# A change to a kernel

A Trainium2 kernel in raw Bass. Each change is traced through the code before it is run; then its result is given, and at the end why.

## The inputs

The reference program's inputs, by name, type and shape:

~~~text
L0_attn_u: float32 [8, 512, 128]
L0_attn_dt: float32 [64]
L0_attn_A: float32 [64]
L0_attn_Bmat: float32 [128, 64]
L0_attn_C: float32 [64, 128]
L0_attn_D: float32 [128]
L0_attn_norm_w: float32 [128]
L0_ffn_w_red: float32 [128, 16]
L0_ffn_wg: float32 [8, 16]
L0_ffn_W1: float32 [8, 128, 256]
L0_ffn_b1: float32 [8, 256]
L0_ffn_W2: float32 [8, 256, 128]
L0_ffn_b2: float32 [8, 128]
L0_c: float32 [8, 128]
L0_wmod: float32 [128, 768]
L1_attn_Wq: float32 [1024, 128]
L1_attn_Wk: float32 [1024, 128]
L1_attn_Wv: float32 [1024, 128]
L1_attn_Wlr: float32 [32, 128]
L1_attn_Wbeta: float32 [32, 128]
L1_attn_Wo: float32 [128, 1024]
L1_attn_W_in_init: float32 [1, 64, 16, 64]
L1_attn_W_out_init: float32 [1, 64, 16, 64]
L1_ffn_Wg: float32 [128, 8]
L1_ffn_W1: float32 [8, 128, 512]
L1_ffn_b1: float32 [8, 512]
L1_ffn_W2: float32 [8, 512, 128]
L1_ffn_b2: float32 [8, 128]
L1_c: float32 [8, 128]
L1_wmod: float32 [128, 768]
~~~

## The kernel

This version passes the check below. Parts that the changes do not touch are left out, as marked.

~~~python
from contextlib import ExitStack
import concourse.bass as bass
from concourse import mybir
ALU = mybir.AluOpType
ACT = mybir.ActivationFunctionType
AX_X = mybir.AxisListType.X
F32 = mybir.dt.float32
BF16 = mybir.dt.bfloat16
I32 = mybir.dt.int32
ds = bass.ds
P = 128
B, L, C = 8, 512, 128
BP = B // 2
CH = 64
NC = L // CH
T = BP * NC
W8 = NC * C
S = 64
E = 8
F0 = 256
F1 = 512
CAP = 256
H, D = 16, 64
HP = H // 2
HD = H * D
TILES0 = T + E
GRP = 4
ACT_TILES = 5
FRONT_NORMS = ((0, 0), (0, 1), (0, 2), (0, 3), (1, 0), (1, 1), (1, 2), (1, 3))
LN_EPS, RMS_EPS = 1e-5, 1e-6
BASE_LR, BASE_WD = 0.001, 0.9
SA, CA, GA, SB, CB, GB = range(6)
class Chain:
    def __init__(self, eng, sem):
        self.eng, self.sem, self.base, self.k = eng, sem, 0, 0
    def link(self, ins):
        ins.then_inc(self.sem, 1)
        self.k += 1
        self.eng.wait_ge(self.sem, self.base + self.k)
    def enter(self, i, per):
        self.outer, self.per = self.base + self.k, per
        self.base, self.k = self.outer + i * per, 0
    def step(self):
        assert self.k == self.per, (self.k, self.per)
        self.base, self.k = self.outer, 0
    def leave(self, n):
        if self.k:
            self.step()
        self.base = self.outer + n * self.per
def program(nc, A):
    ctx = ExitStack()
    with ctx:
        def sb(name, shape, dt=F32):
            return ctx.enter_context(nc.sbuf_tensor(name, shape, dt))
        def sem(name):
            return ctx.enter_context(nc.semaphore(name))
        x_sb = sb("x_sb", [P, T * C])
        mod = [sb(f"mod{l}", [P, BP * 6 * C]) for l in range(2)]
        ident = sb("ident", [P, P])
        ones_f = sb("ones_f", [P, P])
        hT = sb("hT", [P, (T + 1) * P])
        w_qkv = sb("w_qkv", [P, 3 * HD])
        w_o = sb("w_o", [P, HP * C])
        small = sb("small", [P, 512])
        masks = sb("masks", [P, 4 * P], BF16)
        before, before_own, all_ones, own_ones = (masks[:, n * P:(n + 1) * P] for n in range(4))
        iota_b = sb("iota_b", [P, CAP], BF16)
        consts = sb("consts", [P, 128])
        iota_t, first_w, edges, tile_no = (consts[:, a:b] for a, b in ((0, 40), (40, 48), (56, 88), (88, 120)))
        part_no, batch_bit = consts[:, 120:121], consts[:, 121:122]
        arena = sb("arena", [P, 31744])
        def view(at, n, dt=F32):
            v = arena[:, at:at + n]
            return v if dt is F32 else v.bitcast(dt)
        sums, var, rstd = small[:, 0:T], small[:, 32:32 + T], small[:, 64:64 + T]
        ln_eps, rms_eps = small[:, 96:97], small[:, 97:98]
        dt2, a2, dts, decay = (small[:, 98 + n:99 + n] for n in range(4))
        dt_terms = small[:, 102:106]
        mod_cols = [small[:, 448 + 32 * l:480 + 32 * l] for l in range(2)]
        psum = ctx.enter_context(nc.psum_tensor("psum", [P, 4096], F32))
        ps = [psum[:, 1024 * i:1024 * (i + 1)] for i in (0, 2, 1, 3)]
        xc = view(0, T * C)
        xn = [[view(2048 * k + 1024 * u, W8) for u in range(2)] for k in range(2)]
        h_rows = [view(4096 + 1024 * u, W8) for u in range(2)]
        sq = view(6144, W8)
        rms, ups = ([view(7168 + 1024 * k + L * u, L) for u in range(2)] for k in range(2))
        stats = view(9216, 6 * T)
        xs = [view(9472 + 1024 * u, W8) for u in range(2)]
        a_bc = view(11520, L)
        spread = view(12032, 3 * T)
        states = [view(19712 + L * u, L) for u in range(2)]
        nb, bmat, normw = view(20736, S), view(20800, S), view(20864, 1)
        cmat, d_bc = view(20880, C), view(23024, C)
        c_gated, d_gated = ([view(21008 + 512 * k + C * bp, C) for bp in range(BP)] for k in range(2))
        gate_sign, gate_size = (view(22032 + 496 * n, 496) for n in range(2))
        ct, cth = view(23408, 16), view(23424, 16)
        st = [view(28672 + 512 * l, 512) for l in range(2)]
        wm = [view(29696 + 768 * l, 768) for l in range(2)]
        w1a, w2a, b1a, b2a = view(12288, E * F0), view(14336, E * F0), view(16384, E * F0), view(18432, E * C)
        logits, shifted, e_exp, pick, onehot, cum, rank = (view(19456 + 256 * n, T * E) for n in range(7))
        onehot_b = view(21504, T * E // 2, BF16)
        n_cmp = view(21632, 320)
        tile_hot = view(21952, T * 40)
# ... lines 104 to 139 left out
        h_dram = [nc.dram_tensor(f"h_rows{f}", (B * L, C), F32, kind="Internal").ap() for f in range(2)]
        o_dram = nc.dram_tensor("o_rows", (TILES0 * P, C), F32, kind="Internal").ap()
        y_dram = nc.dram_tensor("y_rows", (P + 2 * B * L, C), F32, kind="Internal").ap()
        group_stats, group_mv, group_rstd, group_bias = (small[:, a:b] for a, b in ((0, 24), (24, 32), (32, 36), (36, 40)))
        qk = [view(2048 * u, 2048) for u in range(2)]
        th = [view(4096 + 1024 * u, 1024) for u in range(2)]
# ... lines 146 to 157 left out
        w_out = [view(24576 + 2048 * bp, 1024) for bp in range(BP)]
        y_gated = small[:, 128:256]
        z_max = small[:, 256:288]
        z_sum, z_rec = ([small[:, 288 + 64 * k + 32 * u:320 + 64 * k + 32 * u] for u in range(2)] for k in range(2))
        s_sum = small[:, 416:432]
        phase_end, passed = sem("phase_end"), sem("passed")
        x_in = [sem(f"x_in{bp}") for bp in range(BP)]
# ... lines 165 to 172 left out
        ln_scaled, h_ready = sem("ln_scaled"), sem("h_ready")
        a0_exp, a0_par, a0_sq, a0_up, a0_rms, a0_rec, a0_scaled, a0_scan, a0_spread, a0_y, a0_gates, a0_shifted, a0_added = (
            sem("a0_" + n) for n in ("exp", "par", "sq", "up", "rms", "rec", "scaled", "scan", "spread", "y", "gates", "shifted", "added"))
        a1_w, wlb_in = sem("a1_w"), sem("wlb_in")
# ... lines 177 to 205 left out
        def tiles(ap, i, n=NC):
            return ap[:, ds(i * (n * C), n * C)].rearrange("p (t c) -> p t c", c=C)
        def mod_of(l, bp, j):
            return mod[l][:, ds(bp * (6 * C) + j * C, C)]
        def over_tiles(ap, n=NC):
            return ap.unsqueeze(1).to_broadcast([P, n, C])
        def finish(eng, n):
            eng.drain().then_inc(phase_end, 1)
            eng.wait_ge(phase_end, 5 * n)
        def after(eng, sem, n):
            if n > 0:
                eng.wait_ge(sem, n)
        def tile_of(t):
            return t % BP * NC + t // BP
        def slot(r, j):
            return 4 * (j // 2) + 2 * r + j % 2
        def apart(eng):
            eng.sem_inc(passed, 1)
        def experts_of(eng, g):
            four = eng.value_load(t_exp_i[0:1, ds(g, 1)], min_val=0, max_val=E ** GRP - 1)
            return [((four >> (3 * t)) & (E - 1)).with_bounds(min_val=0, max_val=E - 1) for t in range(GRP)]
        @block.sync
        def _(sp):
            col = lambda v: v.rearrange("(a b) -> a b", b=1)
            row = lambda v: v.rearrange("(a b) -> a b", a=1)
            def load_x(bp):
                for be in range(2):
                    sp.dma_start(x_sb[be * CH:(be + 1) * CH, bp * W8:(bp + 1) * W8].rearrange("p (t c) -> p t c", c=C),
                                 A["L0_attn_u"][2 * bp + be].rearrange("(t p) c -> p t c", p=CH)).then_inc(x_in[bp], 16)
# ... lines 235 to 245 left out
            for be in range(2):
                sp.dma_start(cmat[be * S:be * S + S], A["L0_attn_C"]).then_inc(a0_in, 16)
            sp.dma_start(d_bc, row(A["L0_attn_D"]).to_broadcast([P, C])).then_inc(a0_in, 16)
            load_x(2)
            sp.dma_start(wg_s[0:E, :], A["L0_ffn_wg"]).then_inc(gw, 16)
# ... lines 251 to 254 left out
            sp.dma_start(w2a.rearrange("r (e j c) -> r e j c", e=E, j=2),
                         A["L0_ffn_W2"].rearrange("e (j r) c -> r e j c", r=P)).then_inc(f0_w, 16)
            sp.dma_start(b1a, A["L0_ffn_b1"].rearrange("(a e) f -> a (e f)", a=1).to_broadcast([P, E * F0])).then_inc(f0_w, 16)
            sp.dma_start(b2a, A["L0_ffn_b2"].rearrange("(a e) f -> a (e f)", a=1).to_broadcast([P, E * C])).then_inc(f0_w, 16)
            for n, w in enumerate(("Wq", "Wk", "Wv")):
                sp.dma_start(w_qkv[:, n * HD:(n + 1) * HD], A[f"L1_attn_{w}T"]).then_inc(a1_w, 16)
# ... lines 261 to 265 left out
            def load_w_in(bp):
                for be in range(2):
                    half = slice(be * 512, be * 512 + 512)
                    for r in range(2):
                        sp.dma_start(w_in[bp][r * D:(r + 1) * D, half].rearrange("d (p c) -> d p c", c=D),
                                     A["W_inT"].rearrange("(p r) d c -> r d p c", r=2)[r]).then_inc(w_set, 16)
# ... lines 272 to 306 left out
            for n in range(2 * BP):
                r0 = P + n * NC * P
                sp.dma_start(y_dram[r0:r0 + NC * P, :].rearrange("(t p) c -> p t c", p=P),
                             hT[:, T * P:(T + 1) * P].unsqueeze(1).to_broadcast([P, NC, C])).then_inc(y_zeroed, 16)
            finish(sp, 4)
            sp.dma_start(wg1, A["L1_ffn_Wg"]).then_inc(gw, 16)
            sp.dma_start(b1t, A["L1_b1_cols"]).then_inc(f1_b, 16)
            sp.dma_start(b2b, A["L1_ffn_b2"].rearrange("(a e) f -> a (e f)", a=1).to_broadcast([P, E * C])).then_inc(f1_b, 16)
            def expert_weights(e, u):
                sp.dma_start(w1s[u], A["L1_ffn_W1"].rearrange("e c f -> (e c) f")[ds(e * C, C), :]).then_inc(f1_w[u], 16)
# ... lines 317 to 327 left out
                    e = i * 2 + u
                    sp.wait_ge(h_mm, e + (TILES0 - 1))
                    expert_weights(e, u)
            finish(sp, 6)
            for bp in range(BP):
                for k in range(2):
                    r0 = P + k * B * L + bp * NC * P
                    sp.dma_start(back1[:, (2 * bp + k) * W8:(2 * bp + k + 1) * W8].rearrange("p (t c) -> p t c", c=C),
                                 y_dram[r0:r0 + NC * P, :].rearrange("(t p) c -> p t c", p=P)).then_inc(y_in[bp], 16)
            for b in range(B):
                bp, be = divmod(b, 2)
                sp.wait_ge(x_final, bp + 1)
                sp.dma_start(A["out"][b].rearrange("(t p) c -> p t c", p=CH),
                             x_sb[be * CH:(be + 1) * CH, bp * W8:(bp + 1) * W8].rearrange("p (t c) -> p t c", c=C)
                             ).then_inc(out_sem, 16)
            finish(sp, 7)
            sp.wait_ge(out_sem, 16 * B)
        @block.gpsimd
        def _(pool):
            chain = Chain(pool, pool_step)
            chain.link(pool.memset(ident[:, :], 0.0))
            chain.link(pool.memset(ones_f[:, :], 1.0))
            chain.link(pool.memset(ln_eps, LN_EPS))
            chain.link(pool.memset(rms_eps, RMS_EPS))
            chain.link(pool.memset(hT[:, T * P:(T + 1) * P], 0.0))
            chain.link(pool.affine_select(out=ident[:, :], in_=ident[:, :], compare_op=ALU.not_equal, fill=1.0, base=0,
                               pattern=[[-1, P]], channel_multiplier=1))
            chain.link(pool.memset(masks[:, :], 1.0))
            chain.link(pool.memset(part_no, 0.0))
            chain.link(pool.affine_select(out=masks[:, 0:2 * P].rearrange("q (k p) -> q k p", k=2), in_=masks[:, 0:2 * P].rearrange("q (k p) -> q k p", k=2),
                               compare_op=ALU.is_gt, fill=0.0, base=0, pattern=[[0, 2], [1, P]], channel_multiplier=-1))
            chain.link(pool.memset(before_own[0:CH, CH:P], 0.0))
            chain.link(pool.memset(own_ones[0:CH, CH:P], 0.0))
            chain.link(pool.memset(own_ones[CH:P, 0:CH], 0.0))
            imprecise = dict(allow_small_or_imprecise_dtypes=True)
            chain.link(pool.iota(iota_b[:, :], pattern=[[1, CAP]], base=0, channel_multiplier=0, **imprecise))
            chain.link(pool.iota(iota_t, pattern=[[1, 40]], base=0, channel_multiplier=0, **imprecise))
            chain.link(pool.iota(first_w, pattern=[[-1, E]], base=E, channel_multiplier=0, **imprecise))
            chain.link(pool.iota(edges, pattern=[[P, T]], base=0, channel_multiplier=0, **imprecise))
            chain.link(pool.iota(tile_no, pattern=[[1, T]], base=0, channel_multiplier=0, **imprecise))
            chain.link(pool.iota(part_no, pattern=[[0, 1]], base=0, channel_multiplier=1, **imprecise))
            chain.link(pool.memset(batch_bit[0:CH], 0.0))
            chain.link(pool.memset(batch_bit[CH:P], 1.0))
            pool.sem_inc(consts_made, 1)
            for u in range(2):
                chain.link(pool.memset(xs[u], 0.0))
                pool.sem_inc(o_stored[u], 16)
            pool.sem_inc(consts_made, 1)
            for k, bp in FRONT_NORMS:
                pool.wait_ge(fr_rates[k], bp + 1)
                after(pool, fr_turned[k], bp - 1)
                for t in range(ACT_TILES, NC):
                    n = bp * NC + t
                    last = pool.tensor_scalar(xn[k][bp % 2][:, t * C:(t + 1) * C], x_sb[:, n * C:(n + 1) * C],
                                              rstd[:, n:n + 1], sums[:, n:n + 1], ALU.mult, ALU.add)
                last.then_inc(fr_normed_too[k], 1)
            finish(pool, 1)
            def add_shift(l, j):
                with pool.Fori(0, BP) as bp:
                    pool.wait_ge(ln_scaled, bp + 1)
                    pool.tensor_tensor(tiles(xc, bp), tiles(xc, bp), over_tiles(mod_of(l, bp, j)), ALU.add).then_inc(h_ready, 1)
            def rows_of(table, n):
                return bass.IndirectOffsetOnAxis(ap=table[:, n:n + 1], axis=0)
            def gather_back(n):
                c, bp = divmod(n, BP)
                after(pool, group_taken, c - 1)
                apart(pool)
                pool.indirect_dma_start(back[c % 2][:, bp * C:(bp + 1) * C], None, o_dram[:, :], rows_of(slot_i, bp * NC + c),
                                        bounds_check=TILES0 * P - 1, oob_is_err=False).then_inc(back_in[c % 2], 16)
            finish(pool, 2)
            for u in range(2):
                pool.wait_ge(h_stored[u], 32)
            for g in range(TILES0 // GRP):
                u = g % 2
                pool.wait_ge(x_turned, g + 1)
                apart(pool)
                for t in range(GRP):
                    pool.indirect_dma_start(gx[u][:, t * C:(t + 1) * C], None, h_dram[0][:, :], rows_of(ids_i, g * GRP + t),
                                            bounds_check=B * L - 1, oob_is_err=False).then_inc(gathered[u], 16)
            finish(pool, 3)
            pool.tensor_copy(eye[0:D, :], ident[0:D, 0:D])
# ... lines 409 to 413 left out
            def decay(w, k, t, done):
                w4 = w[t % BP].rearrange("r (b p c) -> r b p c", b=2, c=D)
                d4 = wd[:, tile_of(t) * 32:tile_of(t) * 32 + 32].rearrange("r (b k p) -> r k b p", b=2, k=2)[:, k]
                pool.tensor_tensor(w4, w4, d4.unsqueeze(3).to_broadcast([P, 2, HP, D]), ALU.mult).then_inc(done, 1)
            def decay_out(t):
                pool.wait_ge(pe_ow, t + 1)
                after(pool, wout_new, t - 3)
                decay(w_out, 1, t, wout_dec)
            def decay_in(t):
                pool.wait_ge(pe_z, 2 * t + 2)
                after(pool, win_new, t - 3)
                decay(w_in, 0, t, win_dec)
            def rate(x, k, t, done):
                x3 = x.rearrange("r (h d) -> r h d", d=D)
                pool.tensor_tensor(x3, x3, lr[:, tile_of(t) * 32 + k * H:tile_of(t) * 32 + k * H + H].unsqueeze(2).to_broadcast([P, H, D]),
                                   ALU.mult).then_inc(done, 1)
            def scale_v(t):
                pool.wait_ge(vtok_out, t + 1)
                pool.wait_ge(group_rates, t // BP + 1)
                rate(v_tok[t % 2], 1, t, v_scaled)
            def scale_k(t):
                pool.wait_ge(ktok_out, t + 1)
                rate(k_tok, 0, t, k_scaled)
            def normalise_p(t, k, done):
                pool.wait_ge(z_summed, t + 1)
                z4 = zs[t % 2].rearrange("r (s k b n) -> r s k b n", s=8, k=2, b=2)[:, :, k]
                r3 = z_rec[t % 2].rearrange("r (s k b) -> r s k b", s=8, k=2)[:, :, k]
                pool.tensor_tensor(z4, z4, r3.unsqueeze(3).to_broadcast([P, 8, 2, CH]), ALU.mult).then_inc(done, 1)
            def make_g(t):
                pool.wait_ge(am_done, t + 1)
                pool.tensor_tensor(g_tok, g_tok, p_tok, ALU.mult).then_inc(g_done, 1)
            def add_y(t):
                pool.wait_ge(y_scaled, t + 1)
                x = x_sb[:, tile_of(t) * C:(tile_of(t) + 1) * C]
                pool.tensor_tensor(x, x, y_gated, ALU.add).then_inc(x_added, 1)
# ... lines 449 to 471 left out
            def fetch_rows(e):
                pool.wait_ge(x_turned, e + (TILES0 // GRP + 1))
                apart(pool)
                for t in range(2):
                    pool.indirect_dma_start(gx1[e % 2][:, t * C:(t + 1) * C], None, h_dram[1][:, :], rows_of(ids_i, e + E * t),
                                            bounds_check=B * L - 1, oob_is_err=False).then_inc(gathered[e % 2], 16)
            def scatter_rows(e, t):
                pool.indirect_dma_start(y_dram[:, :], rows_of(ids_i, e + (2 * E + E * t)), o1_st[e % 2][:, t * C:(t + 1) * C], None,
                                        bounds_check=P + 2 * B * L - 1, oob_is_err=False).then_inc(y_scattered[e % 2], 16)
# ... lines 481 to 502 left out
        def _(act):
            act.wait_ge(c_in, 32)
            act.activation(cth, ct, ACT.Tanh, scale=0.5).then_inc(cond_tanh, 1)
            act.wait_ge(dt_in, 64)
            act.activation(dt_terms[:, 0:1], dt2, ACT.Exp, scale=-1.0).then_inc(a0_exp, 1)
            act.wait_ge(a0_par, 1)
            act.activation(decay, dt_terms[:, 3:4], ACT.Exp, scale=-1.0).then_inc(a0_exp, 1)
            act.wait_ge(consts_made, 1)
            def root(k, bp):
                a, b = bp * NC, (bp + 1) * NC
                act.wait_ge(fr_var[k], bp + 1)
                act.activation(rstd[:, a:b], var[:, a:b], ACT.Sqrt, bias=ln_eps, scale=1.0 / C).then_inc(fr_std[k], 1)
            def norm(k, bp):
                act.wait_ge(fr_rates[k], bp + 1)
                after(act, fr_turned[k], bp - 1)
                for t in range(ACT_TILES):
                    n = bp * NC + t
                    last = act.activation(xn[k][bp % 2][:, t * C:(t + 1) * C], x_sb[:, n * C:(n + 1) * C], ACT.Identity,
                                          scale=rstd[:, n:n + 1], bias=sums[:, n:n + 1])
                last.then_inc(fr_normed[k], 1)
            def columns_out(l):
                act.wait_ge(mod_mm, 1 + (2 * BP + 1) * l)
                act.activation(mod_cols[l], ps[1][:, 0:32], ACT.Copy).then_inc(mod_out, 1)
            def modulation_out(l, bp):
                act.wait_ge(mod_mm, 2 + BP * l + bp)
                act.activation(mod[l][:, bp * 6 * C:(bp + 1) * 6 * C], ps[(2 if l == 0 else 0) + bp % 2][:, 0:6 * C], ACT.Copy
                               ).then_inc(mod_out, 1)
            def first_hT(bp):
                act.wait_ge(cols_set, 1)
                act.wait_ge(fr_turned[0], bp + 1)
                for be in range(2):
                    b = 2 * bp + be
                    last = act.activation(hT[:, bp * W8 + be * L:bp * W8 + (be + 1) * L], ps[bp % 2][:, be * L:(be + 1) * L], ACT.Identity,
                                          scale=mod_cols[0][:, b:b + 1], bias=mod_cols[0][:, B + b:B + b + 1])
                last.then_inc(fr_hT[0], 1)
                after(act, a0_up, bp)
                for be in range(2):
                    b = 2 * bp + be
                    last = act.activation(sq[:, be * L:(be + 1) * L], ps[bp % 2][:, be * L:(be + 1) * L], ACT.Square,
                                          scale=mod_cols[0][:, b:b + 1], bias=mod_cols[0][:, B + b:B + b + 1])
                last.then_inc(a0_sq, 1)
            def rms_root(bp):
                act.wait_ge(a0_up, bp + 1)
                after(act, a0_scaled, bp - 1)
                act.activation(rms[bp % 2], ps[2][:, L:2 * L], ACT.Sqrt, bias=rms_eps, scale=1.0 / C).then_inc(a0_rms, 1)
            def spread_states(bp):
                u = bp % 2
                act.wait_ge(a0_scan, bp + 1)
                after(act, a0_y, bp - 1)
                for be in range(2):
                    half = slice(be * S, be * S + S)
                    last = act.activation(xs[u][half, :].rearrange("r (t e n) -> r t e n", e=2, n=CH)[:, :, be, :],
                                          states[u][half, :].rearrange("r (t n) -> r t n", n=CH), ACT.Copy)
                last.then_inc(a0_spread, 1)
            def second_hT(bp):
                act.wait_ge(fr_turned[1], bp + 1)
                for be in range(2):
                    b = 2 * bp + be
                    last = act.activation(hT[:, bp * W8:(bp + 1) * W8].rearrange("c (t e n) -> c e t n", e=2, n=CH)[:, be],
                                          ps[0][:, be * L:(be + 1) * L].rearrange("c (t n) -> c t n", n=CH), ACT.Identity,
                                          scale=mod_cols[0][:, 2 * B + b:2 * B + b + 1], bias=mod_cols[0][:, 3 * B + b:3 * B + b + 1])
                last.then_inc(fr_hT[1], 1)
            def rows_back(bp):
                act.wait_ge(fr_back, bp + 1)
                after(act, h_stored[bp % 2], 16 * (bp // 2))
                act.activation(h_rows[bp % 2].rearrange("p (t r c) -> p r t c", r=2, c=C // 2),
                               ps[1].rearrange("p (r t c) -> p r t c", r=2, c=C // 2), ACT.Copy).then_inc(fr_rows, 1)
            columns_out(0)
            root(0, 0)
# ... lines 572 to 581 left out
            act.wait_ge(gw, 33)
            act.activation(wg_n[0:E, 0:1], wg_t[0:E, 0:1], ACT.Sqrt).then_inc(gw, 1)
            root(0, 2)
            norm(0, 2)
# ... lines 586 to 620 left out
            def normalise():
                act.wait_ge(fr_var[0], BP + 1)
                act.activation(rstd, var, ACT.Sqrt, bias=ln_eps, scale=1.0 / C).then_inc(fr_std[0], 1)
                act.wait_ge(fr_rates[0], BP + 1)
                with act.Fori(0, BP) as bp:
                    for t in range(ACT_TILES):
                        last = act.activation(xc[:, ds(bp * W8 + t * C, C)], x_sb[:, ds(bp * W8 + t * C, C)], ACT.Identity,
                                              scale=rstd[:, ds(bp * NC + t, 1)], bias=sums[:, ds(bp * NC + t, 1)])
                    last.then_inc(fr_normed[0], 1)
            def out_of_turn():
                with act.Fori(0, 2) as i:
                    for u in range(2):
                        bp = i * 2 + u
                        act.wait_ge(fr_turned[0], bp + (BP + 1))
                        act.activation(hT[:, ds(bp * W8, W8)], ps[u][:, :], ACT.Copy).then_inc(fr_hT[0], 1)
# ... lines 636 to 640 left out
            def group_root(c):
                act.wait_ge(group_var, c + 1)
                after(act, group_normed, c)
                act.activation(group_rstd, group_mv.rearrange("p (b k) -> p b k", k=2)[:, :, 1], ACT.Sqrt, bias=ln_eps).then_inc(group_std, 1)
            def group_norm(c):
                act.wait_ge(group_rated, c + 1)
                after(act, group_turned, c)
                for bp in range(BP):
                    t = bp * NC + c
                    last = act.activation(group_x[:, bp * C:(bp + 1) * C], x_sb[:, t * C:(t + 1) * C], ACT.Identity,
                                          scale=group_rstd[:, bp:bp + 1], bias=group_bias[:, bp:bp + 1])
                last.then_inc(group_normed, 1)
            def group_hT_out(c):
                act.wait_ge(group_turned, c + 1)
                for b in range(B):
                    bp, be = divmod(b, 2)
                    at = (bp * NC + c) * P + be * CH
                    last = act.activation(hT[:, at:at + CH], ps[1][:, 512 + b * CH:512 + (b + 1) * CH], ACT.Identity,
                                          scale=mod_cols[1][:, b:b + 1], bias=mod_cols[1][:, B + b:B + b + 1])
                last.then_inc(group_hT, 1)
            def group_tanh_of(c):
                act.wait_ge(group_tok, c + 1)
                after(act, group_summed, c)
                act.activation(t_tok, ps[1 if c else 0][:, 512:768], ACT.Tanh, scale=0.5).then_inc(group_tanh, 1)
            def v_out(t):
                act.wait_ge(pe_pv, t + 1)
                after(act, pe_a, t - 1)
                act.activation(vT[t % 2], ps[0], ACT.Copy).then_inc(vT_out, 1)
            def v_tok_out(t):
                act.wait_ge(pe_vt, t + 1)
                after(act, pe_gout, t - 1)
                act.activation(by_pairs(v_tok[t % 2]), by_halves(ps[1]), ACT.Copy).then_inc(vtok_out, 1)
            def q_tanh(t):
                act.wait_ge(pe_pq, t + 1)
                after(act, silu_q, t)
                act.activation(th[0], ps[1], ACT.Tanh, scale=0.5).then_inc(tanh_q, 1)
            def k_tanh(t):
                act.wait_ge(pe_pk, t + 1)
                after(act, silu_k, t)
                act.activation(th[1], ps[3], ACT.Tanh, scale=0.5).then_inc(tanh_k, 1)
            def exponentials(t, jh):
                z = zs[t % 2][:, jh * 1024:(jh + 1) * 1024]
                act.wait_ge(z_centered, 2 * t + jh + 1)
                act.activation(z, z, ACT.Exp, scale=0.5).then_inc(z_exp, 1)
            def p_tok_out(t):
                act.wait_ge(pe_pt, t + 1)
                after(act, g_done, t)
                after(act, pe_gout, t)
                act.activation(by_pairs(p_tok), by_halves(ps[3]), ACT.Copy).then_inc(ptok_out, 1)
            def k_tok_out(t):
                act.wait_ge(pe_kt, t + 1)
                after(act, pe_gin, t)
                act.activation(by_pairs(k_tok), by_halves(ps[2]), ACT.Copy).then_inc(ktok_out, 1)
            def by_pairs(x):
                return x.rearrange("r (p k d) -> r k p d", k=2, d=D)
            def by_halves(x):
                return x.rearrange("r (k p d) -> r k p d", k=2, d=D)
            def w_outT_out(t):
                act.wait_ge(pe_wt, t + 1)
                after(act, pe_a, t)
                act.activation(w_outT, ps[2], ACT.Copy).then_inc(woutT_out, 1)
            def oT_of(t):
                act.wait_ge(pe_ow, t + 1)
                after(act, pe_y, t)
                act.activation(oT, ps[0], ACT.Copy).then_inc(oT_out, 1)
# ... lines 706 to 748 left out
            with act.Fori(0, E // 2) as i:
                for u in range(2):
                    e = i * 2 + u
                    act.wait_ge(h_mm, e + (TILES0 + 1))
                    for j in range(4):
                        last = act.activation(hg1[u][:, j * 256:(j + 1) * 256], ps[1 + u][:, j * 256:(j + 1) * 256],
                                              ACT.Gelu_apprx_tanh, bias=b1t[:, ds(e * 4 + j, 1)])
                    last.then_inc(hg_ready, 1)
            finish(act, 6)
            for bp in range(BP):
                act.wait_ge(y_in[bp], 32)
                for t in range(NC):
                    at = (2 * bp + 1) * W8 + t * C
                    last = act.activation(back1[:, at:at + C], back1[:, at:at + C], ACT.Copy,
                                          scale=wk[:, T + bp * NC + t:T + bp * NC + t + 1])
                last.then_inc(y_second, 1)
            finish(act, 7)
        @block.vector
        def _(dve):
# ... lines 768 to 776 left out
                last.then_inc(fr_measured[k], 1)
                dve.wait_ge(fr_measured[k], bp + 1)
                s3 = stats.rearrange("p (t s) -> p s t", s=6)[:, :, a:b]
                diff, both = spread[:, T + a:T + b], spread[:, 2 * T + a:2 * T + b]
                dve.tensor_tensor(sums[:, a:b], s3[:, 1, :], s3[:, 4, :], ALU.add)
                dve.tensor_tensor(both, s3[:, 2, :], s3[:, 5, :], ALU.add)
                chain.link(dve.tensor_tensor(diff, s3[:, 1, :], s3[:, 4, :], ALU.subtract))
                chain.link(dve.tensor_tensor(diff, diff, diff, ALU.mult))
                dve.scalar_tensor_tensor(var[:, a:b], diff, C / 4.0, both, ALU.mult, ALU.add).then_inc(fr_var[k], 1)
            def rates(k, bp):
                a, b = bp * NC, (bp + 1) * NC
                dve.wait_ge(fr_std[k], bp + 1)
                chain.link(dve.reciprocal(rstd[:, a:b], rstd[:, a:b]))
                dve.scalar_tensor_tensor(sums[:, a:b], sums[:, a:b], -0.5, rstd[:, a:b], ALU.mult, ALU.mult).then_inc(fr_rates[k], 1)
            def hold_gate(l, j):
                g = mod[l][:, :].rearrange("p (b j c) -> p b j c", j=6, c=C)[:, :, j, :]
                for half in (slice(0, 2), slice(2, 4)):
                    h = g[:, half]
                    t3, t4 = (x[:, 0:2 * C].rearrange("p (b c) -> p b c", c=C) for x in (gate_sign, gate_size))
                    chain.link(dve.tensor_scalar(t3, h, 0.0, 2.0, ALU.is_ge, ALU.mult))
                    chain.link(dve.scalar_tensor_tensor(t4, h, -1.0, h, ALU.mult, ALU.max))
                    chain.link(dve.tensor_scalar(t4, t4, 0.25, None, ALU.max))
                    chain.link(dve.scalar_tensor_tensor(h, t3, -1.0, t4, ALU.add, ALU.mult))
            def scale_up(bp):
                dve.wait_ge(a0_rms, bp + 1)
                dve.reciprocal(rms[bp % 2], rms[bp % 2]).then_inc(a0_rec, 1)
                dve.wait_ge(a0_rec, bp + 1)
                after(dve, a0_scan, bp - 1)
                dve.tensor_tensor(ups[bp % 2], ps[2][:, 0:L], rms[bp % 2], ALU.mult).then_inc(a0_scaled, 1)
            def scan(bp):
                u = bp % 2
                dve.wait_ge(a0_scaled, bp + 1)
                after(dve, a0_spread, bp - 1)
                dve.tensor_tensor_scan(states[u], a_bc, ups[u], 0.0, ALU.mult, ALU.add).then_inc(a0_scan, 1)
            def add_d(bp):
                dve.wait_ge(fr_normed[0], bp + 1)
                dve.wait_ge(fr_normed_too[0], bp + 1)
                dve.tensor_tensor(tiles(x_sb, bp), tiles(x_sb, bp), over_tiles(d_gated[bp]), ALU.add).then_inc(a0_shifted, 1)
            def add_y0(bp):
                dve.wait_ge(a0_y, bp + 1)
                dve.wait_ge(a0_shifted, bp + 1)
                dve.tensor_tensor(tiles(x_sb, bp), tiles(x_sb, bp), ps[3][:, :].rearrange("p (t c) -> p t c", c=C), ALU.add
                                  ).then_inc(a0_added, 1)
            measure(0, 0)
            dve.wait_ge(cond_tanh, 1)
            chain.link(dve.scalar_tensor_tensor(cth, cth, 1.0, ct, ALU.add, ALU.mult))
            for l in range(2):
                dve.tensor_scalar(st[l].rearrange("k (b n) -> k b n", n=CH),
                                  cth[:, 8 * l:8 * l + 8].unsqueeze(2).to_broadcast([P, B, CH]), 0.5, None, ALU.mult
                                  ).then_inc(cond_spread, 1)
            dve.wait_ge(a0_exp, 1)
            chain.link(dve.tensor_scalar(dt_terms[:, 1:2], dt_terms[:, 0:1], 1.0, None, ALU.add))
            chain.link(dve.reciprocal(dts, dt_terms[:, 1:2]))
            chain.link(dve.scalar_tensor_tensor(dt_terms[:, 2:3], a2, -1.0, a2, ALU.mult, ALU.max))
            dve.tensor_tensor(dt_terms[:, 3:4], dt_terms[:, 2:3], dts, ALU.mult).then_inc(a0_par, 1)
# ... lines 832 to 838 left out
            dve.wait_ge(a0_exp, 2)
            chain.link(dve.tensor_copy(a_bc, decay.to_broadcast([P, L])))
            chain.link(dve.tensor_scalar(cmat, cmat, dts, None, ALU.mult))
            rates(0, 1)
# ... lines 843 to 856 left out
            chain.link(dve.tensor_scalar(wg_t[0:E, 1:2], wg_n[0:E, 0:1], 1e-4, None, ALU.max))
            chain.link(dve.reciprocal(wg_t[0:E, 2:3], wg_t[0:E, 1:2]))
            dve.tensor_scalar(wg_n[0:E, :], wg_s[0:E, :], wg_t[0:E, 2:3], None, ALU.mult).then_inc(gw, 1)
            add_d(0)
# ... lines 861 to 888 left out
            def logits_out(f, dst):
                dve.wait_ge(lg_mm, f + 1)
                at = 0 if f else L
                dve.tensor_copy(dst, ps[2][:, at:at + T * E]).then_inc(lg_out, 1)
            te = lambda ap: ap.rearrange("p (t e) -> p t e", e=E)
            over_e = lambda ap: ap.unsqueeze(2).to_broadcast([P, ap.shape[1], E])
            over_t = lambda ap, n=T: ap.unsqueeze(1).to_broadcast([P, n, ap.shape[1]])
            logits_out(0, logits)
            finish(dve, 1)
# ... lines 898 to 941 left out
            dve.tensor_tensor(r3[:, :, 0, :], t3, tile_no.unsqueeze(2).to_broadcast([P, T, 40]), ALU.mult)
            dve.tensor_scalar(r3[:, :, 1, :], t3, part_no, None, ALU.mult).then_inc(rhs_ready, 1)
            with dve.Fori(0, T // 8) as i:
                dve.tensor_tensor(r_hot[:, ds(i * (8 * P), 8 * P)].rearrange("p (t s) -> p t s", s=P), over_t(iota_b[:, 0:P], 8),
                                  row_f[:, ds(i * 8, 8)].unsqueeze(2).to_broadcast([P, 8, P]), ALU.is_equal).then_inc(hot_made, 1)
            dve.wait_ge(ids_mm, 1)
            chain.link(dve.tensor_copy(id_f, ps[2][:, 0:80]))
# ... lines 949 to 960 left out
            def add_bias1(g):
                of = experts_of(dve, g)
                for t, e in enumerate(of):
                    dve.wait_ge(h_mm, g * GRP + (t // 2 * 2 + 2))
                    dve.tensor_tensor(hb[:, t * F0:(t + 1) * F0], ps[1][:, t * F0:(t + 1) * F0], b1a[:, ds(e * F0, F0)],
                                      ALU.add).then_inc(hb_ready, 1)
            def turned_out(g):
                dve.wait_ge(hg_turned, g + 1)
                dve.tensor_copy(hgT, ps[2][:, :]).then_inc(hgT_ready, 1)
            def add_bias2(g, u, n):
                of = experts_of(dve, g)
                dve.wait_ge(o_stored[u], n * 16 + 16)
                dve.wait_ge(o_mm, g * GRP + GRP)
                for t, e in enumerate(of):
                    dve.tensor_tensor(o_st[u][:, t * C:(t + 1) * C], ps[3][:, t * C:(t + 1) * C], b2a[:, ds(e * C, C)],
                                      ALU.add).then_inc(o_ready, 1)
            def rows_out(g):
                dve.wait_ge(x_turned, g + 3)
                dve.tensor_copy(xg, ps[0][:, 0:GRP * C]).then_inc(xg_ready, 1)
# ... lines 980 to 996 left out
            def group_take(c):
                b3 = back[c % 2].rearrange("p (b c) -> p b c", c=C)
                of_tiles = score.rearrange("p (b t) -> p b t", t=NC)[:, :, c].unsqueeze(2).to_broadcast([P, BP, C])
                gates = mod[0][:, :].rearrange("p (b j c) -> p b j c", j=6, c=C)[:, :, GB, :]
                dve.wait_ge(back_in[c % 2], c // 2 * 64 + 64)
                chain.link(dve.tensor_tensor(b3, b3, of_tiles, ALU.mult))
                chain.link(dve.tensor_tensor(b3, b3, gates, ALU.mult))
                dve.tensor_tensor(x4[:, :, c, :], x4[:, :, c, :], b3, ALU.add).then_inc(group_taken, 1)
# ... lines 1005 to 1014 left out
            def group_rate(c):
                dve.wait_ge(group_std, c + 1)
                chain.link(dve.reciprocal(group_rstd, group_rstd))
                mv = group_mv.rearrange("p (b k) -> p b k", k=2)
                dve.scalar_tensor_tensor(group_bias, mv[:, :, 0], -1.0, group_rstd, ALU.mult, ALU.mult).then_inc(group_rated, 1)
# ... lines 1020 to 1031 left out
            def q_silu(t):
                dve.wait_ge(tanh_q, t + 1)
                after(dve, pe_z, 2 * t - 2)
                dve.scalar_tensor_tensor(qk[t % 2][:, 0:1024], th[0], 1.0, ps[1], ALU.add, ALU.mult).then_inc(silu_q, 1)
            def k_silu(t):
                dve.wait_ge(tanh_k, t + 1)
                after(dve, pe_z, 2 * t - 2)
                after(dve, pe_kt, t - 1)
                dve.scalar_tensor_tensor(qk[t % 2][:, 1024:2048], th[1], 1.0, ps[3], ALU.add, ALU.mult).then_inc(silu_k, 1)
            def maxima(t, jh):
                dve.wait_ge(pe_z, 2 * t + jh + 1)
                dve.tensor_reduce(z_max[:, 16 * jh:16 * jh + 16], h3(ps[2 + jh]), AX_X, ALU.max).then_inc(z_maxed, 1)
            def centre(t, jh):
                dve.wait_ge(z_maxed, 2 * t + jh + 1)
                after(dve, pe_pt, t - 1)
                after(dve, pe_ow, t - 1)
                dve.tensor_tensor(h3(zs[t % 2][:, jh * 1024:(jh + 1) * 1024]), h3(ps[2 + jh]),
                                  z_max[:, 16 * jh:16 * jh + 16].unsqueeze(2).to_broadcast([P, 16, CH]), ALU.subtract).then_inc(z_centered, 1)
            def add_up(t, jh):
                dve.wait_ge(z_exp, 2 * t + jh + 1)
                dve.tensor_reduce(z_sum[t % 2][:, 16 * jh:16 * jh + 16], h3(zs[t % 2][:, jh * 1024:(jh + 1) * 1024]), AX_X, ALU.add
                                  ).then_inc(z_added, 1)
            def invert(t):
                dve.wait_ge(z_added, 2 * t + 2)
                after(dve, pk_norm, t - 1)
                after(dve, pq_norm, t - 1)
                dve.reciprocal(z_rec[t % 2], z_sum[t % 2]).then_inc(z_summed, 1)
            def weigh(t):
                dve.wait_ge(pe_a, t + 1)
                dve.wait_ge(ptok_out, t + 1)
                after(dve, pe_gin, t)
                dve.tensor_tensor(g_tok, p_tok, ps[0], ALU.mult).then_inc(pa_done, 1)
            def mean(t):
                dve.wait_ge(pa_done, t + 1)
                dve.tensor_reduce(s_sum, h3(g_tok), AX_X, ALU.add).then_inc(s_done, 1)
            def difference(t):
                dve.wait_ge(s_done, t + 1)
                dve.tensor_tensor(h3(g_tok), h3(ps[0]), s_sum.unsqueeze(2).to_broadcast([P, H, D]), ALU.subtract).then_inc(am_done, 1)
            def update_out(t):
                dve.wait_ge(pe_gout, t + 1)
                dve.wait_ge(wout_dec, t + 1)
                dve.tensor_tensor(w_out[t % BP], w_out[t % BP], ps[1], ALU.add).then_inc(wout_new, 1)
            def update_in(t):
                dve.wait_ge(pe_gin, t + 1)
                dve.wait_ge(win_dec, t + 1)
                dve.tensor_tensor(w_in[t % BP], w_in[t % BP], ps[0], ALU.add).then_inc(win_new, 1)
            def gate_y(t):
                dve.wait_ge(pe_y, t + 1)
                after(dve, x_added, t)
                dve.tensor_tensor(y_gated, ps[1][:, 0:C], mod_of(1, t % BP, GA), ALU.mult).then_inc(y_scaled, 1)
# ... lines 1082 to 1222 left out
            with dve.Fori(0, 2 * T // 8) as n:
                dve.tensor_tensor(pos_hot[:, ds(n * (8 * P), 8 * P)].rearrange("p (t s) -> p t s", s=P), over_t(iota_b[:, 0:P], 8),
                                  row1[:, ds(n * 8, 8)].unsqueeze(2).to_broadcast([P, 8, P]), ALU.is_equal).then_inc(hot_made, 1)
            dve.wait_ge(ids_mm, 2)
            id3 = id_f[:, 0:32].rearrange("p (j m) -> p j m", j=2)
# ... lines 1228 to 1238 left out
            def slot_rows_out(e):
                dve.wait_ge(x_turned, e + (TILES0 // GRP + 3))
                dve.tensor_copy(xg1, ps[0][:, 0:2 * C]).then_inc(xg_ready, 1)
            def results_out(e, u):
                dve.wait_ge(o1_free, e + 1)
                dve.wait_ge(o_mm, e + (TILES0 + 1))
                dve.tensor_tensor(o1_st[u].rearrange("p (t c) -> p t c", c=C),
                                  ps[3][:, u * 512:u * 512 + 2 * C].rearrange("p (t c) -> p t c", c=C),
                                  over_tiles(b2b[:, ds(e * C, C)], 2), ALU.add).then_inc(o_ready, 1)
# ... lines 1248 to 1268 left out
        def _(pe):
            def rows_half(r):
                return slice(r * CH, r * CH + CH)
            def columns(l):
                pe.wait_ge(wm_in[l], 16)
                pe.wait_ge(cond_spread, l + 1)
                for k, j in enumerate((CA, SA, CB, SB)):
                    mm = pe.matmul(ps[1][:, k * B:(k + 1) * B], wm[l][:, j * C:(j + 1) * C],
                                   st[l].rearrange("k (b n) -> k b n", n=CH)[:, :, 0], start=True, stop=True)
                mm.then_inc(mod_mm, 1)
            def modulation(l, bp):
                out = ps[(2 if l == 0 else 0) + bp % 2]
                for a, b in ((0, 512), (512, 768)):
                    mm = pe.matmul(out[:, a:b], st[l][:, bp * P:(bp + 1) * P], wm[l][:, a:b], start=True, stop=True)
                mm.then_inc(mod_mm, 1)
# ... lines 1284 to 1300 left out
            def read_states(bp):
                pe.wait_ge(a0_spread, bp + 1)
                after(pe, a0_added, bp)
                for t in range(NC):
                    mm = pe.matmul(ps[3][:, t * C:(t + 1) * C], xs[bp % 2][:, t * P:(t + 1) * P], c_gated[bp], start=True, stop=True)
                mm.then_inc(a0_y, 1)
# ... lines 1307 to 1335 left out
            pe.matmul(ps[3][:, 512:512 + E], wred_t[0:16, :], wg_t[0:16, :], start=True, stop=True).then_inc(gw, 1)
            pe.wait_ge(a0_rms, 1)
            up_and_squares(1)
            pe.wait_ge(gw, 39)
# ... lines 1340 to 1342 left out
            turn_rows(0, 3, ps[1])
            pe.wait_ge(a0_rms, 2)
            up_and_squares(2)
            read_states(1)
            pe.wait_ge(a0_sq, 3)
            turn_rows(1, 0, ps[0])
            pe.wait_ge(a0_rms, 3)
            up_and_squares(3)
            read_states(2)
            pe.wait_ge(a0_rms, 4)
            back_and_gate(0)
            pe.wait_ge(fr_hT[1], 1)
# ... lines 1355 to 1366 left out
            def turn(bp):
                pe.wait_ge(h_ready, bp + 1)
                if bp >= 2:
                    pe.wait_ge(fr_hT[0], bp + (BP - 1))
                for t in range(NC):
                    mm = pe.transpose(ps[bp % 2][:, t * P:(t + 1) * P], xc[:, bp * W8 + t * C:bp * W8 + (t + 1) * C], ident[:, :])
                mm.then_inc(fr_turned[0], 1)
# ... lines 1374 to 1402 left out
            def turn_x(g, u, n):
                pe.wait_ge(gathered[u], n * (16 * GRP) + 16 * GRP)
                for t in range(GRP):
                    mm = pe.transpose(ps[0][:, t * P:(t + 1) * P], gx[u][:, t * C:(t + 1) * C], ident[:, :])
                mm.then_inc(x_turned, 1)
            def first_product(g):
                of = experts_of(pe, g)
                pe.wait_ge(xg_ready, g + 1)
                for t, e in enumerate(of):
                    pe.matmul(ps[1][:, t * F0:(t + 1) * F0], xg[:, t * P:(t + 1) * P], w1a[:, ds(e * F0, F0)],
                              start=True, stop=True).then_inc(h_mm, 1)
            def turn_hidden(g):
                pe.wait_ge(hg_ready, g + 1)
                for t in range(2 * GRP):
                    mm = pe.transpose(ps[2][:, t * P:(t + 1) * P], hb[:, t * P:(t + 1) * P], ident[:, :])
                mm.then_inc(hg_turned, 1)
# ... lines 1419 to 1442 left out
            def group_turn(c):
                pe.wait_ge(group_normed, c + 1)
                for bp in range(BP):
                    mm = pe.transpose(ps[1][:, 512 + bp * P:512 + (bp + 1) * P], group_x[:, bp * C:(bp + 1) * C], ident[:, :])
                mm.then_inc(group_turned, 1)
            def group_tokens(c):
                pe.wait_ge(group_hT, c + 1)
                for bp in range(BP):
                    at = (bp * NC + c) * P
                    mm = pe.matmul(ps[1 if c else 0][:, 512 + bp * 64:512 + (bp + 1) * 64], hT[:, at:at + P], w_lb, start=True, stop=True)
                mm.then_inc(group_tok, 1)
# ... lines 1454 to 1463 left out
            def project(t, j, bank, done):
                at = tile_of(t) * P
                for p in range(HP):
                    mm = pe.matmul(ps[bank][:, p * P:(p + 1) * P], w_qkv[:, j * HD + p * P:j * HD + (p + 1) * P], hT[:, at:at + P],
                                   start=True, stop=True)
                mm.then_inc(done, 1)
            def half(q):
                return slice(q * D, q * D + D)
            def col(*at):
                n = 0
                for k, size in at:
                    n = n * size + k
                return slice(n * D, n * D + D)
            def heads(js):
                for j in js:
                    for e in range(2):
                        for be in range(2):
                            for r in range(2):
                                yield j, e, be, r, r ^ e, 2 * j + e, slot(r, j)
            def pairs(js):
                for j in js:
                    for be in range(2):
                        for e in range(2):
                            for r in range(2):
                                yield j, e, be, r, r ^ e, 2 * j + e, slot(r, j)
            def turn_halves(out, of, at):
                for n in range(HP):
                    for r in range(2):
                        mm = pe.transpose(out[:, col((r, 2), (n, HP))], of[half(r), at(n):at(n) + P], eye[half(r), :])
                return mm
            def states_turn(t):
                for j in range(4):
                    for be in range(2):
                        for q in range(2):
                            at = (be * 8 + 2 * j) * D
                            mm = pe.transpose(ps[2][:, col((q, 2), (j, 4), (be, 2))], w_out[t % BP][half(q), at:at + P], eye[half(q), :])
                mm.then_inc(pe_wt, 1)
            def states_q(t):
                for j, e, be, r, q, p, s in pairs(range(4)):
                    at = s * 256 + be * D
                    mm = pe.matmul(ps[0][half(r), col((q, 2), (j, 4), (be, 2))], w_out[t % BP][half(q), col((be, 2), (j, 4), (r, 2))],
                                   zs[t % 2][half(q), at:at + D], start=True, stop=True)
                mm.then_inc(pe_ow, 1)
            def y_of(t):
                pe.wait_ge(oT_out, t + 1)
                for n in range(HP):
                    mm = pe.matmul(ps[1][:, 0:C], oT[:, n * P:(n + 1) * P], w_o[:, n * C:(n + 1) * C], start=(n == 0), stop=(n == HP - 1))
                mm.then_inc(pe_y, 1)
            def grad_in(t):
                pe.wait_ge(g_done, t + 1)
                pe.wait_ge(k_scaled, t + 1)
                for j, e, be, r, q, p, s in heads(range(4)):
                    mm = pe.matmul(ps[0][half(r), col((be, 2), (p, HP))], k_tok[half(be), col((p, HP), (r, 2))],
                                   g_tok[half(be), col((r, 2), (j, 4), (q, 2))], start=True, stop=True)
                mm.then_inc(pe_gin, 1)
            def grad_out(t):
                pe.wait_ge(ptok_out, t + 1)
                pe.wait_ge(v_scaled, t + 1)
                for j, e, be, r, q, p, s in heads(range(4)):
                    mm = pe.matmul(ps[1][half(q), col((be, 2), (j, 4), (r, 2))], p_tok[half(be), col((r, 2), (j, 4), (q, 2))],
                                   v_tok[t % 2][half(be), col((p, HP), (r, 2))], start=True, stop=True)
                mm.then_inc(pe_gout, 1)
            def k_turn(t):
                pe.wait_ge(silu_k, t + 1)
                turn_halves(ps[2], qk[t % 2], lambda p: 1024 + p * P).then_inc(pe_kt, 1)
            def p_turn(t):
                pe.wait_ge(pk_norm, t + 1)
                turn_halves(ps[3], zs[t % 2], lambda n: slot(n // 4, n % 4) * 256 + P).then_inc(pe_pt, 1)
            def v_turn(t):
                pe.wait_ge(vT_out, t + 1)
                turn_halves(ps[1], vT[t % 2], lambda p: p * P).then_inc(pe_vt, 1)
            def a_of(t):
                pe.wait_ge(woutT_out, t + 1)
                pe.wait_ge(oT_out, t + 1)
                for j, e, be, r, q, p, s in heads(range(4)):
                    mm = pe.matmul(ps[0][half(be), col((r, 2), (j, 4), (q, 2))], vT[t % 2][half(r), col((p, HP), (be, 2))],
                                   w_outT[half(r), col((q, 2), (j, 4), (be, 2))], start=True, stop=True)
                mm.then_inc(pe_a, 1)
            def logits_of(t, jh):
                after(pe, win_new, t - 3)
                x4 = qk[t % 2].rearrange("r (k p b n) -> r k p b n", k=2, p=HP, b=2)
                for j, e, be, r, q, p, s in pairs((2 * jh, 2 * jh + 1)):
                    out = ps[2 + jh].rearrange("r (s k b n) -> r s k b n", s=4, k=2, b=2)[half(q), s % 4, :, be, :]
                    mm = pe.matmul(out, w_in[t % BP][half(r), col((be, 2), (p, HP))], x4[half(r), :, p, be, :], start=True, stop=True)
                mm.then_inc(pe_z, 1)
# ... lines 1549 to 1659 left out
            def turn_slots(e, u, n):
                pe.wait_ge(gathered[u], n * 32 + (16 * TILES0 // 2 + 32))
                for t in range(2):
                    mm = pe.transpose(ps[0][:, t * P:(t + 1) * P], gx1[u][:, t * C:(t + 1) * C], ident[:, :])
                mm.then_inc(x_turned, 1)
            def slots_first(e, u, n):
                pe.wait_ge(f1_w[u], n * 16 + 16)
                pe.wait_ge(xg_ready, e + (g0 + 1))
                for j in range(4):
                    mm = pe.matmul(ps[1 + u][:, j * 256:(j + 1) * 256], w1s[u][:, j * P:(j + 1) * P], xg1, start=True, stop=True)
                mm.then_inc(h_mm, 1)
# ... lines 1671 to 1692 left out
INS = ["L0_attn_u", "L0_attn_dt", "L0_attn_A", "L0_attn_Bmat", "L0_attn_C", "L0_attn_D", "L0_attn_norm_w",
# ... lines 1694 to 1711 left out
def kernel(**inputs):
# ... lines 1713 to 1717 left out
    A = {n: nc.dram_tensor(f"in_{n}", a.shape, mybir.dt.from_np(a.dtype), kind="ExternalInput").ap()
         for n, a in arrays.items()}
    A["out"] = nc.dram_tensor("out_x", (B, L, C), F32, kind="ExternalOutput").ap()
# ... lines 1721 to 1724 left out
~~~

## The check

Each version is built for the chip and then run in the instruction-level simulator with its race detector on. The run must end, and the outputs must be finite and agree with the reference within bounds. A version can fail by a data race, a semaphore race, a deadlock, NaN or inf, wrong values, a read of memory that it has not written, or a refusal by the build. The simulator fills memory that was never written with NaN and refuses most reads of bytes that still belong to an earlier tile.

## Change 1, to the kernel above

~~~diff
--- before.py
+++ after.py
@@ -373,6 +373,10 @@
                 chain.link(pool.memset(xs[u], 0.0))
                 pool.sem_inc(o_stored[u], 16)
             pool.sem_inc(consts_made, 1)
+            def invert_rms(bp):
+                pool.wait_ge(a0_rms, bp + 1)
+                r3 = rms[bp % 2].rearrange("p (k n) -> p k n", n=P)
+                pool.tensor_tensor(r3, ones_f.unsqueeze(1).to_broadcast([P, L // P, P]), r3, ALU.divide).then_inc(a0_rec, 1)
             for k, bp in FRONT_NORMS:
                 pool.wait_ge(fr_rates[k], bp + 1)
                 after(pool, fr_turned[k], bp - 1)
@@ -798,8 +802,6 @@
                     chain.link(dve.tensor_scalar(t4, t4, 0.25, None, ALU.max))
                     chain.link(dve.scalar_tensor_tensor(h, t3, -1.0, t4, ALU.add, ALU.mult))
             def scale_up(bp):
-                dve.wait_ge(a0_rms, bp + 1)
-                dve.reciprocal(rms[bp % 2], rms[bp % 2]).then_inc(a0_rec, 1)
                 dve.wait_ge(a0_rec, bp + 1)
                 after(dve, a0_scan, bp - 1)
                 dve.tensor_tensor(ups[bp % 2], ps[2][:, 0:L], rms[bp % 2], ALU.mult).then_inc(a0_scaled, 1)
~~~

### Trace

1. Hunk one, on the Pool queue, adds `def invert_rms(bp)`: a wait on `a0_rms` at bp + 1, a view `r3` of `rms[bp % 2]` as [P, 4, 128], a `tensor_tensor` divide with `ones_f` as numerator, and an increment of `a0_rec`. Hunk two, in the Vector queue's `scale_up`, removes `dve.wait_ge(a0_rms, bp + 1)` and the `dve.reciprocal(rms[bp % 2], rms[bp % 2]).then_inc(a0_rec, 1)`. The wait on `a0_rec`, the wait on `a0_scan` and the multiply into `ups` stay. No buffer, bank or semaphore is allocated anew.

2. Shapes and placement of the new body. L = 512 and P = 128, so `r3` has 4 blocks of 128, and `ones_f` broadcast over 4 gives [128, 4, 128]. `rms` is `view(7168 + 512 * u, 512)` in the arena, so both inputs are SBUF and Pool may read them; PSUM is not touched. `ones_f` is written by `chain.link(pool.memset(ones_f[:, :], 1.0))` earlier on the same queue, with a wait after it. Whether the divide is accepted on Pool the Trainium skill does not say. This matters only if the body is ever executed.

3. Is the body executed? A `def` inside the Pool function emits nothing until it is called. The Pool text following it reads `for k, bp in FRONT_NORMS:`, `pool.wait_ge(fr_rates[k], bp + 1)`, `after(pool, fr_turned[k], bp - 1)`, the loop over t from 5 to 7, `last.then_inc(fr_normed_too[k], 1)`, then `finish(pool, 1)`. All of that stretch is printed, and no line says `invert_rms(...)`.

4. Could a call sit in a left-out line? The name is new with this change, and the diff has only two hunks: the first shifts by +4 (373 to 373, six lines to ten) and the second begins at 798 to 802, exactly that +4. So nothing was inserted between them. Left-out lines are unchanged, and a line of the passing kernel could not call a name that did not exist there. No divide is emitted for bp = 0, 1, 2 or 3.

5. Who increments `a0_rec` now? Before, the only printed increment was the removed reciprocal, which raised it to 1, 2, 3, 4 just ahead of the waits for 1, 2, 3, 4. An additional unseen increment would have let the old wait pass before the reciprocal had finished; the printed lines show none. After the change the semaphore stays at 0.

6. Is `scale_up` really called? The calls are in left-out lines, so the chain is followed backwards from printed ones. PE calls `read_states(1)` in full view, which waits `a0_spread` at 2. ACT raises `a0_spread` in `spread_states` after `act.wait_ge(a0_scan, bp + 1)`. The Vector `scan` raises `a0_scan` after `dve.wait_ge(a0_scaled, bp + 1)`. `a0_scaled` is raised in printed text only by the last line of `scale_up`. So the passing kernel reaches `scale_up` for bp = 0 first.

7. First trip by hand, bp = 0. ACT writes `rms[0]` with the square root and `a0_rms` becomes 1. The Vector queue reaches `dve.wait_ge(a0_rec, 1)` with `a0_rec` = 0. The skill's architecture page says each engine has its own instruction stream and that they synchronise only through semaphores; no stream holds an increment for this one. The Vector queue therefore stops there, and `ups[0]` is never written.

8. What follows. `a0_scaled` stays 0, so `a0_scan` and `a0_spread` stay 0, and PE stops at the latest at `read_states(1)`. `finish(dve, 1)` is never reached, so `phase_end` cannot reach 5 and Pool, SP and ACT cannot pass their `finish(eng, 1)`. The middle trips bp = 1, 2 and the last, bp = 3, never start.

9. Could something else be met earlier? The lost `a0_rms` wait would have protected the read of `rms`, but the multiply stands behind the `a0_rec` wait and never issues, so no stale or un-inverted root is consumed. The unused body allocates nothing and evaluates nothing, so it gives the builder no divide or broadcast to refuse. No new access exists to race.

10. Weighing: the removed reciprocal was the producer for the retained wait, and its replacement is defined but never called. The stall is certain on every schedule, at bp = 0 in the first phase. The forecast is a deadlock with the Vector queue waiting for `a0_rec` at 1.

Verdict before the run: it deadlocks (chance of passing: 2 in 100).

### Result

The version deadlocked.

~~~text
DeadlockException: Deadlock detected!
simulate(): machine quiescent with 22 timeline(s) still parked — deadlock:
  core 0 I-131: parked on SemWait { wait: SyncWait { sync_type: semaphore, id: 128, ant_name: Some("fr_rows"), wait_mode: sem_ge_imm, wait_value: Some(1), wait_reg: None }, receive_overhead_ns: 0 }
  core 0 I-1584: parked on SemWait { wait: SyncWait { sync_type: semaphore, id: 142, ant_name: Some("a0_up"), wait_mode: sem_ge_imm, wait_value: Some(2), wait_reg: None }, receive_overhead_ns: 8 }
  core 0 I-3189: parked on SemWait { wait: SyncWait { sync_type: semaphore, id: 144, ant_name: Some("a0_rec"), wait_mode: sem_ge_imm, wait_value: Some(1), wait_reg: None }, receive_overhead_ns: 7 }
[cut]
~~~

## Trying a fix

Steps 3, 5 and 7 already found the fault: I-3189 is parked on `a0_rec` at 1, which only the uncalled `invert_rms` would raise. I-1584 lacks `a0_up` 2; the message is cut. A repair needs four Pool calls that precede the waits depending on them. The handle `ones_f` also gets its slice.

~~~diff
--- before.py
+++ after.py
@@ -377,6 +377,8 @@
                 pool.wait_ge(a0_rms, bp + 1)
                 r3 = rms[bp % 2].rearrange("p (k n) -> p k n", n=P)
-                pool.tensor_tensor(r3, ones_f.unsqueeze(1).to_broadcast([P, L // P, P]), r3, ALU.divide).then_inc(a0_rec, 1)
-            for k, bp in FRONT_NORMS:
+                pool.tensor_tensor(r3, ones_f[:, :].unsqueeze(1).to_broadcast([P, L // P, P]), r3, ALU.divide).then_inc(a0_rec, 1)
+            for m, (k, bp) in enumerate(FRONT_NORMS):
+                if 2 <= m < 2 + BP:
+                    invert_rms(m - 2)
                 pool.wait_ge(fr_rates[k], bp + 1)
                 after(pool, fr_turned[k], bp - 1)
~~~

`a0_rec` rises to 1, 2, 3 and 4, each before the norm two places later. PE prints `up_and_squares(1)` before `turn_rows(0, 3, ps[1])` and `up_and_squares(2)` before `turn_rows(1, 0, ps[0])`, so those roots likely need no later Pool norm. The first call rests on the same order in left-out lines, and the third on where ACT places `rms_root(2)`. The divide on Pool now reaches the build for the first time and may be refused. A pass is more likely than not. Chance of passing: 70 in 100.

The patched version was refused by the build.

~~~text
AssertionError: tensor_tensor on nc.gpsimd: divide with in0 dt.float32, in1 dt.float32 and out dt.float32 has no Pool-engine datapath: with a floating-point out the Pool engine runs only pow, or add, subtract and mult on floating-point inputs (neuron-cc: NCC_IBIR766 "the Pool engine only supports pow/add/subtract/mult for float TensorTensor", or NCC_IXCG966 / NCC_IXCG083 when in0 is a 32- or 64-bit integer); use nc.vector.tensor_tensor
  line 1725, in kernel: program(nc, A)
  line 345, in program: @block.gpsimd
  line 382, in _: invert_rms(m - 2)
  line 379, in invert_rms: pool.tensor_tensor(r3, ones_f[:, :].unsqueeze(1).to_broadcast([P, L // P, P]), r3, ALU.divide).then_inc(a0_rec, 1)
~~~

### A second try, on top of the first

The run shows that the first patch reached the body and fell short: the missing calls are there, at line 382, and the divide they first build is refused at line 379. The deadlock itself could not be retested, because the build stops before the simulation. The message says that Pool, for a floating-point output, runs only pow, add, subtract and mult in a `tensor_tensor`. Here in0, in1 and out are all float32, so `ALU.divide` has no datapath there. The divide came with change 1. Moving it to the Vector queue would undo the change, so the repair must name the reciprocal with a supported operation. For a positive root, the power of -1 is the same number. That needs the root as in0 and a tensor of -1.0 as in1: one new column, written before its first use and broadcast over L.

~~~diff
--- before.py
+++ after.py
@@ -59,4 +59,5 @@
         ident = sb("ident", [P, P])
         ones_f = sb("ones_f", [P, P])
+        minus_one = sb("minus_one", [P, 1])
         hT = sb("hT", [P, (T + 1) * P])
         w_qkv = sb("w_qkv", [P, 3 * HD])
@@ -348,4 +349,5 @@
             chain.link(pool.memset(ident[:, :], 0.0))
             chain.link(pool.memset(ones_f[:, :], 1.0))
+            chain.link(pool.memset(minus_one[:, :], -1.0))
             chain.link(pool.memset(ln_eps, LN_EPS))
             chain.link(pool.memset(rms_eps, RMS_EPS))
@@ -376,6 +378,5 @@
             def invert_rms(bp):
                 pool.wait_ge(a0_rms, bp + 1)
-                r3 = rms[bp % 2].rearrange("p (k n) -> p k n", n=P)
-                pool.tensor_tensor(r3, ones_f[:, :].unsqueeze(1).to_broadcast([P, L // P, P]), r3, ALU.divide).then_inc(a0_rec, 1)
+                pool.tensor_tensor(rms[bp % 2], rms[bp % 2], minus_one[:, :].to_broadcast([P, L]), ALU.pow).then_inc(a0_rec, 1)
             for m, (k, bp) in enumerate(FRONT_NORMS):
                 if 2 <= m < 2 + BP:
~~~

The message names pow as supported, `rms_eps` keeps the root positive, and the chain orders the memset before the first pow. The printed `sb` tensors sum to 51584 words, or 206336 bytes per partition, under 208 KiB; the new column likely fits unless left-out lines allocate much. The chain's extra link is counted by the chain itself. What remains is the untested order of the four calls, chiefly the first and the third, against left-out ACT, PE and Vector lines. Chance of passing: 77 in 100.

The patched version passed the check.

The run confirms that the four calls supply the increments and that `ALU.pow` on Pool builds and gives results within bounds; the patched version was not run on a chip. The patch cures both faults. It gives up the divide. It also holds Pool's norms from (0, 2) on behind the roots, whose values these norms do not read. That the four calls close no cycle of waits rests in part on left-out ACT, PE and Vector lines; the passing run bears it out.

## Why change 1 failed

The rule comes from the code: a wait for a count that the semaphore does not yet hold needs an increment from an instruction that some queue issues, and a function's definition issues none. Before the change, the removed reciprocal stood on the Vector queue just ahead of the wait that counted it, so each call of `scale_up` brought its own increment. A chip would hang too, since the Trainium skill's page on debugging hangs names unsatisfiable semaphore waits as a cause.

The second fault has its rule in the build's message: an elementwise operation has to exist on the engine that it is moved to. The uncalled function hid it, because the builder sees only instructions that are issued.

The trace in hindsight. The forecast was right. Steps 3 to 5 decided it and hold. Step 8's bound on PE, "at the latest at `read_states(1)`", holds: ACT's wait for `a0_up` at 2 suggests that PE stopped earlier, likely around `up_and_squares(1)`. The calls of `scale_up` and the first `finish` of SP and ACT are in left-out lines, so steps 6 and 8 rest on inference there. Step 2's doubt about the divide on Pool is settled by the first try: once called, the build refused it. The patched version uses a power of -1 instead.

To carry over. When a change moves a semaphore's producer to another engine inside a new function, check that the function's calls supply the count that each remaining wait needs, since a definition alone issues no increment. Check also that each call stands ahead of whatever on its queue depends on that wait, and that the new engine supports the operation in it.
